# A change to a kernel

A Trainium2 kernel in Tile for eight cores. Each change is traced through the code before it is run; then its result is given, and at the end why.

## The inputs

From the reference program:

~~~python
kernel_name = 'mk_macaron_d1_jaxref_r4_28c420'
~~~

The reference program's inputs, by name, type and shape, before any split over the cores:

~~~text
L0_attn_x: bfloat16 [1, 4096, 256]
L0_attn_Wk: bfloat16 [256, 256]
L0_attn_Wq: bfloat16 [256, 256]
L0_attn_Wv: bfloat16 [256, 256]
L0_attn_Wo: bfloat16 [256, 256]
L0_attn_bo: bfloat16 [256]
L0_attn_kln_g: bfloat16 [16]
L0_attn_kln_b: bfloat16 [16]
L0_attn_qln_g: bfloat16 [16]
L0_attn_qln_b: bfloat16 [16]
L0_ffn_base_W: bfloat16 [256, 256]
L0_ffn_base_b: bfloat16 [256]
L0_ffn_shared_A: bfloat16 [16, 256]
L0_ffn_shared_B: bfloat16 [256, 16]
L0_ffn_routed_A: bfloat16 [6, 16, 256]
L0_ffn_routed_B: bfloat16 [6, 256, 16]
L0_ffn_router_W: bfloat16 [6, 256]
L0_ffn_router_b: bfloat16 [6]
~~~

## The kernel

This version passes the check below. Parts that the changes do not touch are left out, as marked.

~~~python
import concourse.bass as bass
import concourse.tile as tile
from concourse import mybir
F32 = mybir.dt.float32
F16 = mybir.dt.float16
BF16 = mybir.dt.bfloat16
I32 = mybir.dt.int32
U32 = mybir.dt.uint32
ALU = mybir.AluOpType
ACTF = mybir.ActivationFunctionType
AX = mybir.AxisListType
GROUP = [list(range(8))]
EPS = 1e-5
ONES2 = 1.0 + 16256.0 / 8388608.0
def input_shard_spec():
    return {}
def kernel(tc, ins, outs):
    nc = tc.nc
    out = outs[0]
    x = ins["L0_attn_x"]
    pid = nc.sync.partition_id()
    with (
# ... lines 23 to 25 left out
        tc.psum_pool(name="ps", bufs=1) as ps,
    ):
        MB = ps.tile([128, 512], F32, name="MB")
        ACC = ps.tile([128, 512], F32, name="ACC")
        def b16(bank):
            return bank.bitcast(BF16)
        x_in = cp.tile([128, 4, 256], BF16, name="x_in")
        xv = x.rearrange("o (g c p) d -> (o c) p g d", g=4, c=8)
        nc.sync.dma_start(out=x_in[:, 0:2, :], in_=xv[bass.ds(pid, 1), :, 0:2, :].rearrange("o p g d -> (o p) g d"))
        baseW = cp.tile([128, 2, 256], BF16, name="baseW")
        ext = cp.tile([128, 256], BF16, name="ext")
        nc.sync.dma_start(out=ext[0:96, :], in_=ins["L0_ffn_routed_A"].rearrange("e r i -> (e r) i"))
        bnat = cp.tile([128, 2, 113], BF16, name="bnat")
        ball = cp.tile([128, 256], BF16, name="ball")
        rb = cp.tile([128, 6], BF16, name="rb")
        wqkv = cp.tile([128, 3, 2, 256], BF16, name="wqkv")
        lnp = cp.tile([128, 4, 16], BF16, name="lnp")
        lncol = cp.tile([16, 4], BF16, name="lncol")
        wo = cp.tile([128, 2, 256], BF16, name="wo")
        bob = cp.tile([128, 256], BF16, name="bob")
# ... lines 46 to 64 left out
        epsc = cp.tile([128, 1], F32, name="epsc")
        nc.vector.memset(epsc[:], EPS)
        tiny = cp.tile([128, 1], F32, name="tiny")
        nc.vector.memset(tiny[:], 1e-30)
        mhalf = cp.tile([128, 1], F32, name="mhalf")
        nc.vector.memset(mhalf[:], -0.5)
        ebase = cp.tile([128, 10], F32, name="ebase")
        nc.vector.memset(ebase[:], 2.718281828459045)
        hw = [cp.tile([128, 113], BF16, name=f"hw{i}") for i in range(4)]
        lgp = [cp.tile([128, 16], F32, name=f"lgp{i}") for i in range(4)]
        for i in range(4):
            nc.vector.memset(lgp[i][:, 6:8], -3.0e38)
        denw = cp.tile([128, 10], F32, name="denw")
        nc.vector.memset(denw[:, 0:8], 1e-6)
        nc.vector.memset(denw[:, 8:10], 1.0)
        ident = cp.tile([128, 128], BF16, name="ident")
# ... lines 81 to 83 left out
        iota6 = cp.tile([128, 6], F32, name="iota6")
        nc.gpsimd.iota(iota6[:], pattern=[[1, 6]], base=0, channel_multiplier=0,
                       allow_small_or_imprecise_dtypes=True)
        perm = cp.tile([128, 2, 4, 16], BF16, name="perm")
# ... lines 88 to 90 left out
        cent = cp.tile([128, 2, 4, 16], BF16, name="cent")
# ... lines 92 to 97 left out
        vones = cp.tile([128, 4, 4, 8], BF16, name="vones")
# ... lines 99 to 106 left out
        sel = cp.tile([32, 4, 8, 16], BF16, name="sel")
# ... lines 108 to 110 left out
        tile16 = cp.tile([16, 8, 16], BF16, name="tile16")
# ... lines 112 to 114 left out
        rqk = [cp.tile([64, 8, 3, 128], BF16, name=f"rqk{i}") for i in range(4)]
        rqk2 = [cp.tile([128, 8, 2, 128], BF16, name=f"rqkb{i}") for i in range(4)]
        sqk = [cp.tile([128, 2, 3, 128], BF16, name=f"sqk{i}") for i in range(4)]
        vaug = [cp.tile([128, 8, 2, 32], BF16, name=f"vaug{i}") for i in range(4)]
        for i in range(4):
            nc.gpsimd.memset(rqk[i][:, :, 1:3, :].bitcast(F32), ONES2)
        wrhs = cp.tile([128, 2, 374], BF16, name="wrhs")
        def prep_base_pe():
            for oc in range(2):
                for ic in range(2):
                    nc.tensor.matmul(T[0][:, 256 * ic + 128 * oc:256 * ic + 128 * oc + 128],
                                     baseW[:, oc, 128 * ic:128 * ic + 128], ident[:], start=True, stop=True)
        def prep_ext_pe():
            for ic in range(2):
                nc.tensor.matmul(T[1][:, 118 * ic:118 * ic + 118], ext[0:118, 128 * ic:128 * ic + 128],
                                 ident[0:118, 0:118], start=True, stop=True)
        def prep_b_pe():
            for oc in range(2):
                nc.tensor.matmul(T[2][0:113, 128 * oc:128 * oc + 128], bnat[:, oc, :], ident[:],
                                 start=True, stop=True)
        serial = iter(range(1000))
        def small(shape, dt=F32):
            return cp.tile(shape, dt, name=f"small{next(serial)}")
        class Norm:
            def __init__(self, dst, src, use_act, std=None):
                self.d, self.s, self.act, self.std = dst, src, use_act, std
                self.lv, self.rs = small([128, 1]), small([128, 1])
                self.st, self.mv = small([128, 6]), small([128, 2])
            def stats(self):
                for step in self.steps().values():
                    step()
            def steps(self):
                v, a, p = nc.vector, nc.scalar, nc.gpsimd
                r = {"bn": lambda: v.bn_stats(self.st[:], self.s), "ag": lambda: v.bn_aggr(self.mv[:], self.st[:])}
                if self.std is not None:
                    r["sub"] = lambda: v.tensor_scalar(self.d, self.s, self.mv[:, 0:1], None, ALU.subtract)
                if self.act:
                    r["ln"] = lambda: a.activation(self.lv[:], self.mv[:, 1:2], ACTF.Ln, bias=epsc[:])
                    r["rs"] = lambda: a.activation(self.rs[:], self.lv[:], ACTF.Exp, scale=-0.5)
                    if self.std is not None:
                        r["sd"] = lambda: a.activation(self.std, self.lv[:], ACTF.Exp, scale=0.5)
                else:
                    r["ln"] = lambda: v.tensor_scalar(self.lv[:], self.mv[:, 1:2], EPS, None, ALU.add)
                    r["rs"] = lambda: p.tensor_tensor(self.rs[:], self.lv[:], mhalf[:], ALU.pow)
                    if self.std is not None:
                        r["sd"] = lambda: p.tensor_tensor(self.std, self.lv[:], self.rs[:], ALU.mult)
                return r
            def apply(self):
                nc.vector.tensor_scalar(self.d, self.s, self.mv[:, 0:1], self.rs[:], ALU.subtract, ALU.mult)
        class Gate:
            def __init__(self, i, pm, use_act, norm):
                self.norm = norm
                self.i, self.pm, self.act, self.lg = i, pm, use_act, lgp[i]
                self.ix, self.ex, self.dx = small([128, 8], U32), small([128, 10]), small([128, 10])
                self.oh, self.ohs = small([128, 2, 6]), small([128, 6])
                self.nm, self.zz = small([128, 7]), small([128, 1])
            def select(self):
                for step in self.select_steps():
                    step()
            def weigh(self):
                for step in self.weigh_steps():
                    step()
# ... lines 177 to 182 left out
                def expo():
                    if self.act:
                        nc.scalar.activation(ex[:], ex[:], ACTF.Exp)
                    else:
                        nc.gpsimd.tensor_tensor(ex[:], ebase[:], ex[:], ALU.pow)
# ... lines 188 to 193 left out
            def weigh_steps(self):
                ex, nm, zz, v = self.ex, self.nm, self.zz, nc.vector
                yield lambda: v.tensor_tensor_reduce(self.dx[:], ex[:], denw[:], 1.0, 0.0, ALU.mult, ALU.add, nm[:, 6:7])
                yield lambda: v.tensor_tensor(nm[:, 0:6], self.ohs[:], ex[:, 0:6], ALU.mult)
                yield lambda: v.reciprocal(zz[:], nm[:, 6:7])
                yield lambda: v.scalar_tensor_tensor(
                    hw[self.i][:, 0:112].rearrange("p (e r) -> p e r", r=16),
                    self.pm[:, 0:112].rearrange("p (e r) -> p e r", r=16), zz[:],
                    nm[:].unsqueeze(2).to_broadcast([128, 7, 16]), ALU.mult, ALU.mult)
        x1 = [cp.tile([128, 256], F32, name=f"x1_{g}") for g in range(4)]
        x1b = [cp.tile([128, 256], F32, name=f"x1b_{g}") for g in range(4)]
        x2T = [cp.tile([128, 2, 128], BF16, name=f"x2T_{i}") for i in range(4)]
        class Ffn:
            def __init__(self, g, src, dst, use_act, tag):
                self.g, self.src, self.dst, self.act = g, src, dst, use_act
                self.xh = cp.tile([128, 256], BF16, name=f"xh{tag}{g}")
                self.xhT = cp.tile([128, 2, 128], BF16, name=f"xhT{tag}{g}")
                self.hT = cp.tile([128, 128], BF16, name=f"hT{tag}{g}")
                self.part = cp.tile([128, 256], F32, name=f"part{tag}{g}")
            def norm(self):
                self.n = Norm(self.xh[:], self.src, self.act, hw[self.g][:, 112:113])
                return self.n
            def stats(self):
                self.norm().stats()
            def tr_in(self, banks, engs):
                transpose2(self.xh, self.xhT, banks, engs)
            def mm(self, pm, parts=((256, 374), (0, 256))):
                self.pm = pm
                for lo, hi in parts:
                    for ic in range(2):
                        nc.tensor.matmul(pm[:, lo:hi], self.xhT[:, ic, :], wrhs[:, ic, lo:hi],
                                         start=(ic == 0), stop=(ic == 1))
                if parts[0][0]:
                    self.gate = Gate(self.g, pm[:, 256:374], self.act, self.n)
            def partial(self):
                nc.vector.scalar_tensor_tensor(self.part[:], self.pm[:, 0:256], self.n.rs[:], self.src,
                                               ALU.mult, ALU.add)
            def tr_h(self, bank, eng):
                nc.tensor.transpose(bank[0:113, :], hw[self.g][:], ident[:])
                self.copy_h(bank, eng)
            def copy_h(self, bank, eng):
                eng(self.hT[0:113, :], bank[0:113, :])
            def lora(self, bank):
                own = bank is not None
                dst = bank if own else self.pm[:, 0:256]
                self.lora_mm(dst, own)
                self.finish(dst, own)
            def lora_mm(self, dst, own):
                nc.tensor.matmul(dst, self.hT[0:113, :], ball[0:113, :], start=own, stop=True, skip_group_check=not own)
            def finish(self, dst, own):
                nc.vector.scalar_tensor_tensor(self.dst, dst, self.n.rs[:], self.part[:] if own else self.src,
                                               ALU.mult, ALU.add)
        class Plan:
            def __init__(self):
                self.tasks, self.end = {}, {}
            def add(self, name, eng, dur, deps, fn, rank, at=0.0):
                self.tasks[name] = (eng, dur, deps, fn, rank, at)
# ... lines 251 to 275 left out
            def start(self, name):
                return self.end[name][0] - self.tasks[name][1] if name in self.end else 1e9
            def rest(self):
                names = [n for t, n in self.order]
                while names and names[-1][0] in "SX":
                    names.pop()
                self.exps = sum(n[0] == "X" for n in names)
                return names
            def emit(self, until):
                for e in [e for e in self.order if e[0] < until and e[1][0] not in "SX"]:
                    self.order.remove(e)
                    self.tasks[e[1]][3]()
        def transpose2(src, dst, banks, engs, what=(1, 1)):
            for ic in range(2):
                if what[0]:
                    to = banks[ic] if len(banks) == 2 else banks[0][:, 128 * ic:128 * ic + 128]
                    nc.tensor.transpose(to[:, 0:128], src[:, 128 * ic:128 * ic + 128], ident[:])
            if not what[1]:
                return
            if len(banks) == 2:
                for ic in range(2):
                    engs[ic](dst[:, ic, :], banks[ic][:, 0:128])
            else:
                engs[0](dst[:], banks[0].rearrange("p (c k) -> p c k", c=2))
        wqT = cp.tile([128, 3, 2, 2, 2, 64], BF16, name="wqT")
        gb = cp.tile([128, 4], F32, name="gb")
        def prep_qkv_pe(t):
            bank = T[(1, 0, 2)[t]]
            rhs = cent if t < 2 else perm
            for kc in range(2):
                for ic in range(2):
                    nc.tensor.matmul(bank[:, 256 * ic + 128 * kc:256 * ic + 128 * kc + 128],
                                     wqkv[:, t, kc, 128 * ic:128 * ic + 128],
                                     rhs[:].rearrange("p h s d -> p (h s d)"), start=True, stop=True)
        def prep_qkv_copy(t, ic):
            bank = T[(1, 0, 2)[t]]
            srcv = bank[:, 256 * ic:256 * ic + 256].rearrange("p (k h s) -> p h k s", k=2, h=2)
            nc.scalar.copy(wqT[:, t, ic, :, :, :], srcv)
        def prep_gb_pe():
            nc.tensor.matmul(MB[:, 0:4], tile16[:].rearrange("p s d -> p (s d)"), lncol[:], start=True, stop=True)
        def prep_gb():
            nc.vector.tensor_scalar(gb[:], MB[:, 0:4], 0.25, None, ALU.mult)
        flag = cp.tile([1, 1], I32, name="flag")
        bt = cp.tile([128, 2, 2, 16], F32, name="bt")
        bs = cp.tile([128, 8], F32, name="bs")
        negu = cp.tile([128, 1], F32, name="negu")
# ... lines 322 to 331 left out
            def norms():
                v.tensor_reduce(bs[:, 1:3], flat[:, 1:3, :], axis=AX.X, op=ALU.add)
            def bound_roots():
                nc.scalar.activation(bs[:, 4:6], bs[:, 1:3], ACTF.Ln, bias=tiny[:])
                nc.scalar.activation(bs[:, 4:6], bs[:, 4:6], ACTF.Exp, scale=0.5)
# ... lines 337 to 342 left out
        def weave(*gens):
            gens = list(gens)
            while gens:
                for a in list(gens):
                    step = next(a, None)
                    if step is None:
                        gens.remove(a)
                    else:
                        step()
        def fill(i):
            nc.vector.tensor_scalar(rqk[i][:, :, 0, :], rqk[i][:, :, 1, :], negu[0:64, :], -1.0 / 256, ALU.mult,
                                    ALU.mult)
        class Qkv:
            def __init__(self, g, q, k, v, var, bc):
                self.g, self.b, self.var, self.bc = g, (q, k, v), var, bc
                self.sq = wp.tile([128, 2, 256], BF16, name="sq")
                self.lv = wp.tile([32, 128], F32, name="lv")
                self.rstd = wp.tile([32, 128], F16, name="rstd")
                self.qc = wp.tile([128, 2, 256], F32, name="qc")
            def mm(self, t):
                for h in range(2):
                    for ic in range(2):
                        nc.tensor.matmul(self.b[t][:, 128 * h:128 * h + 128],
                                         wqT[:, t, ic, h, :, :].rearrange("p k s -> p (k s)"), x2T[self.g][:, ic, :],
                                         start=(ic == 0), stop=(ic == 1))
            def sq_act(self, t):
                nc.scalar.activation(self.sq[:, t, :], self.b[t], ACTF.Square)
            def copy(self, t):
                nc.vector.tensor_copy(self.qc[:, t, :], self.b[t])
            def sq_dve(self, t):
                nc.vector.tensor_tensor(self.sq[:, t, :], self.qc[:, t, :], self.qc[:, t, :], ALU.mult)
            def copy_v(self, eng):
                eng(sqk[self.g][:, :, 2, :], self.b[2].rearrange("p (h n) -> p h n", h=2))
            def sum_sq(self, t, first=0):
                for h in range(2):
                    j = 2 * t + h
                    nc.tensor.matmul(self.var, vones[:, j, :, :].rearrange("p a b -> p (a b)"),
                                     self.sq[:, t, 128 * h:128 * h + 128], start=(t == first and h == 0), stop=(t != first and h == 1))
            def rs(self):
                nc.scalar.activation(self.lv[:], self.var, ACTF.Ln, bias=epsc[0:32, :])
                nc.scalar.activation(self.rstd[:], self.lv[:], ACTF.Exp, scale=-0.5)
            def spread(self, t):
                for h in range(2):
                    j = 2 * t + h
                    nc.tensor.matmul(self.bc[:, 128 * j:128 * j + 128], sel[:, j, :, :].rearrange("p s d -> p (s d)"),
                                     self.rstd[:], start=True, stop=True)
            def scale(self, t):
                nc.vector.scalar_tensor_tensor(sqk[self.g][:, :, t, :],
                                               self.qc[:, t, :].rearrange("p (h n) -> p h n", h=2),
                                               gb[:, 2 * t:2 * t + 1],
                                               self.bc[:, 256 * t:256 * t + 256].rearrange("p (h n) -> p h n", h=2),
                                               ALU.mult, ALU.mult)
            def shift(self, t, on_act):
                dst = sqk[self.g][:, :, t, :]
                if on_act:
                    nc.scalar.activation(dst, dst, ACTF.Identity, bias=gb[:, 2 * t + 1:2 * t + 2])
                else:
                    nc.vector.tensor_scalar(dst, dst, gb[:, 2 * t + 1:2 * t + 2], None, ALU.add)
        def exchange_qkv(g):
            with tc.collective(replica_groups=GROUP, shared_outs=[rqk[g][:]], sems=1, stream="main") as cc:
                (s0,) = cc.sems
                n0 = 0
                for h in range(2):
                    n0 += cc.remote_dma_broadcast_einops(
                        rqk[g][32 * h:32 * h + 16, :, :, :].rearrange("d r t n -> d r (t n)"),
                        sqk[g][:, h, :, :].rearrange("p t n -> p (t n)"),
                        remote_sem=s0, rearrange="R (S d) f -> S d R f", sizes={"S": 8})
                cc.wait_inc(s0, n0, acquire=[rqk[g][:]])
        def vprep(g, bank):
            V = b16(bank)[:, 0:512].rearrange("p (j d) -> p j d", j=8)
            for r in range(8):
                nc.tensor.transpose(V[:, r, :], rqk[g][:, r, 2, :], ident[0:64, 0:64])
            nc.vector.tensor_copy(vaug[g][:], V.rearrange("p j (h d) -> p j h d", h=2))
        def true_max(g, bank):
            band = cp.tile([128, 15 * 128], BF16, name=f"band{g}")
            nc.gpsimd.memset(band[:], 0.0)
            nc.gpsimd.affine_select(out=band[:], in_=band[:], pattern=[[-1, 15 * 128]], compare_op=ALU.is_ge,
                                    fill=-3.0e38, base=7 * 128, channel_multiplier=1)
            maxs = cp.tile([128, 2, 8], F32, name=f"maxs{g}")
            mx8 = cp.tile([128, 8], F32, name=f"mx8{g}")
            qh = cp.tile([64, 128], BF16, name=f"qh{g}")
            sm = cp.tile([128, 512], F32, name=f"sm{g}")
            for h in range(2):
                with tc.For_i(0, 8) as r:
                    ps_s = bank
                    nc.vector.tensor_copy(
                        qh[32 * h:32 * h + 16, :],
                        rqk[g][32 * h:32 * h + 16, bass.ds(r, 1), 0, :].rearrange("p o n -> p (o n)"))
                    for kg in range(2 * g + 2):
                        kgg, r0 = kg // 2, 4 * (kg % 2)
                        nc.tensor.matmul(ps_s[:], qh[32 * h:32 * h + 16, :],
                                         rqk[kgg][32 * h:32 * h + 16, r0:r0 + 4, 1, :],
                                         start=True, stop=True, tile_position=(32 * h, 0))
                        if kgg < g:
                            nc.vector.tensor_reduce(mx8[:, kg:kg + 1], ps_s[:], axis=AX.X, op=ALU.max)
                        else:
                            nc.vector.tensor_tensor(
                                sm[:], ps_s[:], band[:, bass.ds((7 + r0 - r) * 128, 512)], ALU.add)
                            nc.vector.tensor_reduce(mx8[:, kg:kg + 1], sm[:], axis=AX.X, op=ALU.max)
                    nc.vector.tensor_reduce(maxs[:, h, bass.ds(r, 1)], mx8[:, 0:2 * g + 2], axis=AX.X, op=ALU.max)
            neg = cp.tile([128, 16], BF16, name=f"neg{g}")
            nc.vector.tensor_scalar(neg[:], maxs[:].rearrange("p a r -> p (a r)"), -1.0 / 16, None, ALU.mult)
            nt = b16(bank[:])[0:16, 0:128]
            nc.tensor.transpose(nt, neg[:], ident[:])
            ns = cp.tile([16, 128], BF16, name=f"ns{g}")
            nc.vector.tensor_copy(ns[:], nt)
            nd = nc.dram_tensor(f"negd{g}", [16, 128], BF16)
            nc.sync.dma_start(out=nd[:, :], in_=ns[:])
            for h in range(2):
                nc.sync.dma_start(out=rqk[g][32 * h + 16:32 * h + 32, :, 0, :],
                                  in_=nd[8 * h:8 * h + 8, :].partition_broadcast(16))
        repeated, now = {}, [0]
        def guard(g, bank):
            with tc.If(unsafe == 1, preferred_fallthrough_block=False):
                true_max(g, bank)
            repeated[g] = now[0] + 3
            nc.sync.dma_start(out=rqk2[g][64:128, :, :, :], in_=rqk[g][:, :, 0:2, :])
        woT = cp.tile([128, 2, 256], BF16, name="woT")
        wop = cp.tile([128, 2, 2, 8, 16], BF16, name="wop")
        def prep_wo():
            for fc in range(2):
                nc.gpsimd.tensor_copy(wop[:, fc, :, :, :], wo[:, fc, :].rearrange("p (r h d) -> p h r d", r=8, h=2))
        def prep_wo_pe(bank):
            for fc in range(2):
                for h in range(2):
                    nc.tensor.matmul(bank[:, 256 * h + 128 * fc:256 * h + 128 * fc + 128],
                                     wop[:, fc, h, :, :].rearrange("p r d -> p (r d)"), ident[:],
                                     start=True, stop=True)
            nc.vector.tensor_copy(woT[:], bank.rearrange("p (h o) -> p h o", h=2))
        def qap(m, h, lo, w, rep):
            g, r0 = m // 2, 4 * (m % 2)
            src, p = (rqk2[g], 64 + 32 * h) if rep else (rqk[g], 32 * h)
            return src[p:p + 32, r0 + lo:r0 + lo + w, 0, :]
        def kap(b, h, rep):
            g, r = b // 8, b % 8
            src, p = (rqk2[g], 64 + 32 * h) if rep else (rqk[g], 32 * h)
            return src[p:p + 32, r, 1, :]
        def vap(b, h):
            return vaug[b // 8][:, b % 8, h, :]
        chunks = []
        for m in range(8):
            d = 4 * m
            D = [[(m, h, d, 0, 4)] for h in range(2)]
            E = [[(m, h, d + 1, 1, 3), (m, h, d + 3, 3, 1)] for h in range(2)]
            Hf = [[(m, h, d + 2, 2, 2)] for h in range(2)]
            full = [[(m, h, b, 0, 4)] for b in range(d) for h in range(2)]
            chunks += [D + Hf[:1], E + Hf[1:]]
            twos = -len(full) % 3
            cut = len(full) - 2 * twos
            chunks += [full[i:i + 3] for i in range(0, cut, 3)] + [full[i:i + 2] for i in range(cut, len(full), 2)]
        accs = {}
        osend = [cp.tile([64, 1024], BF16, name=f"osend{i}") for i in range(4)]
        orcv = [cp.tile([128, 4, 128], BF16, name=f"orcv{i}") for i in range(4)]
        done_count = {m: 0 for m in range(8)}
        started = set()
        def halves_of(lo, w):
            res = []
            for half in range(2):
                a, b = max(lo, 2 * half), min(lo + w, 2 * half + 2)
                if a < b:
                    res.append((half, a - 2 * half, a - lo, b - a))
            return res
        total = {m: sum(len(halves_of(lo, w)) for c in chunks for bank in c for (mm, h, b, lo, w) in bank if mm == m)
                 for m in range(8)}
        def do_s(n):
            now[0] = n
            S = S_[n % 2]
            widths = []
            used = {0: 0, 1: 0}
            for i, bank in enumerate(chunks[n]):
# ... lines 513 to 516 left out
                for (m, h, b, lo, w) in bank:
                    nc.tensor.matmul(S[:, i, o:o + 128 * w], kap(b, h, rep), qap(m, h, lo, w, rep),
                                     start=True, stop=True, tile_position=((64 if rep else 0) + 32 * h, 0))
                    o += 128 * w
                widths.append(o)
            return widths
        def do_exp(n, widths):
            S = S_[n % 2]
            P = ppool.tile([128, 1536], BF16, name="P")
            off = sum(widths)
            nc.scalar.activation(P[:, 0:off], S[:].rearrange("p a b -> p (a b)")[:, 0:off], ACTF.Exp)
            offs, o = [], 0
            for bank in chunks[n]:
# ... lines 530 to 533 left out
            for cls in (0, 384):
                mine = [f for f in offs if f % 512 == cls]
                if mine:
                    k = len(mine)
                    blk = P[:].rearrange("p (a b) -> p a b", b=512)[:, mine[0] // 512:mine[0] // 512 + k, cls:cls + 128]
                    nc.gpsimd.affine_select(out=blk, in_=blk, pattern=[[0, k], [1, 128]], compare_op=ALU.is_ge,
                                            fill=0.0, base=0, channel_multiplier=-1)
            return P
        def do_av(n, P):
            o = 0
            for bank in chunks[n]:
                for (m, h, b, lo, w) in bank:
                    if m not in accs:
                        a = ACC[:, 256 * (m % 2):256 * (m % 2) + 256]
                        accs[m] = (a, MB[:, 0:256] if m == 7 and not bg else a)
                    for (half, c0, po_, hwid) in halves_of(lo, w):
                        cg = h + 2 * half
                        first = (m, cg) not in started
                        started.add((m, cg))
                        done_count[m] += 1
                        nc.tensor.matmul(accs[m][half][32 * cg:32 * cg + 32, 128 * c0:128 * c0 + 128 * hwid], vap(b, h),
                                         P[:, o + 128 * po_:o + 128 * (po_ + hwid)], start=first,
                                         stop=(done_count[m] > total[m] - 4),
                                         tile_position=(0, 32 * cg), skip_group_check=True)
                    o += 128 * w
                    if done_count[m] == total[m]:
                        finish_m(m)
        def finish_m(m):
            g, half = m // 2, m % 2
            a = accs[m]
            for q in range(2):
                (nc.scalar.copy if m == 7 and q else nc.vector.tensor_copy)(
                    osend[g][:, 512 * half + 256 * q:512 * half + 256 * q + 256], a[q][64 * q:64 * q + 64, :])
            if half:
                bg.append([1, tail(g), False])
        xs = [cp.tile([128, 256], BF16, name=f"xs{g}") for g in range(4)]
        xg = [cp.tile([128, 8, 256], BF16, name=f"xg{g}") for g in range(4)]
        turns = ["second", "front2", "front3", "tail0", "tail1", "tail2", "tail3"]
        def claim(who):
            while turns[0] != who:
                yield 1, False
        def release():
            turns.pop(0)
        def tail(g):
            last = g == 3
            dve, act = nc.vector.tensor_copy, nc.scalar.copy
            nc.gpsimd.tensor_tensor(x1b[g][:], x1[g][:], bob[:], ALU.add)
            with tc.collective(replica_groups=GROUP, shared_outs=[orcv[g][:]], sems=1, stream="main") as cc:
                (s,) = cc.sems
                n = cc.remote_dma_broadcast_einops(
                    orcv[g][:], osend[g][:], remote_sem=s,
                    rearrange="R (q d) (S n) -> S (R d) q n", sizes={"S": 8, "d": 16})
                cc.wait_inc(s, n, acquire=[orcv[g][:]])
            yield 3, False
            yield from claim(f"tail{g}")
            ov = orcv[g][:].rearrange("p (h o) n -> p h o n", o=2)
            on = wp.tile([128, 2, 128], BF16, name="on")
            rl = wp.tile([128, 2, 128], F32, name="rl")
            if last:
                nc.scalar.activation(rl[:], ov[:, :, 1, :], ACTF.Ln)
                nc.scalar.activation(rl[:], rl[:], ACTF.Exp, scale=-1.0)
            else:
                nc.vector.reciprocal(rl[:], ov[:, :, 1, :])
            nc.vector.tensor_tensor(on[:], ov[:, :, 0, :], rl[:], ALU.mult)
            yield 2, False
            po = MB[:, 0:256]
            for h in range(2):
                nc.tensor.matmul(po, on[:, h, :], woT[:, h, :], start=(h == 0), stop=(h == 1))
            x2 = wp.tile([128, 256], F32, name="x2")
            nc.vector.tensor_tensor(x2[:], po, x1b[g][:], ALU.add)
            f = Ffn(g, x2[:], xs[g][:], last, "b")
            f.stats()
            yield 2, True
            if last:
                f.tr_in([b16(MB[:])[:, 0:128], b16(ACC[:])[:, 0:128]], [dve, act])
            else:
                f.tr_in([b16(MB[:])[:, 0:256]], [dve])
            yield from rest(f)
            release()
            parts = 2 if last else 1
            w = 128 // parts
            ov = out.rearrange("o (g r p) d -> g p (o r) d", g=4, r=8)[g]
            with tc.collective(replica_groups=GROUP, shared_outs=[xg[g][:]], sems=parts, stream="main") as cc:
                ns = [cc.remote_dma_broadcast_einops(xg[g][w * j:w * j + w, :, :], xs[g][w * j:w * j + w, :],
                                                     remote_sem=cc.sems[j], repeat="R p f -> S p R f")
                      for j in range(parts)]
                for j in range(parts):
                    cc.wait_inc(cc.sems[j], ns[j], acquire=[xg[g][w * j:w * j + w, :, :]])
            for j in range(parts):
                (nc.sync, nc.scalar)[j].dma_start(out=ov[w * j:w * j + w, :, :], in_=xg[g][w * j:w * j + w, :, :])
        def rest(f):
            yield 1, False
            f.mm(MB[:])
            f.gate.select()
            yield 2, True
            f.gate.weigh()
            f.partial()
            yield 2, True
            last = f.act
            f.tr_h(b16(ACC[:] if last else MB[:])[:, 0:128], nc.scalar.copy if last else nc.vector.tensor_copy)
            yield 1, True
            f.lora(MB[:, 0:256])
            yield 1, True
        bg = []
        def pump(pe_busy):
            for item in list(bg):
                item[0] -= 1
                while item[0] <= 0 and not (pe_busy and not item[2]):
                    try:
                        item[0], item[2] = next(item[1])
                    except StopIteration:
                        bg.remove(item)
                        break
        def second_piece():
            prep_wo()
            release()
            yield 1, True
        def front(g):
            dve = nc.vector.tensor_copy
            f = ffns[g]
            yield from claim(f"front{g}")
            if g == 3:
                yield from rest(f)
            n2 = Norm(xh2[g][:], x1[g][:], False)
            n2.stats()
            fill(g)
            yield 2, True
            n2.apply()
            yield 1, True
            transpose2(xh2[g], x2T[g], [b16(MB[:])[:, 0:256]], [dve])
            yield 1, False
            q = Qkv(g, MB[:, 0:256], MB[:, 256:512], MB[:, 0:256], MB[0:32, 256:384], MB[:])
            q.mm(0)
            q.mm(1)
            for t in range(2):
                q.copy(t)
            for t in range(2):
                q.sq_dve(t)
            yield 2, False
            q.mm(2)
            q.sum_sq(0)
            q.sum_sq(1)
            q.copy_v(dve)
            yield 1, True
            q.rs()
            yield 1, False
            for t in range(2):
                q.spread(t)
            for t in range(2):
                q.scale(t)
                q.shift(t, False)
            yield 1, True
            exchange_qkv(g)
            if g == 2:
                yield 1, True
                ffns[3].stats()
                yield 2, False
                ffns[3].tr_in([b16(MB[:])[:, 0:256]], [dve])
                yield 1, True
            else:
                yield 2, False
                prep_wo_pe(MB[:])
                yield 1, True
            guard(g, MB)
            yield 1, False
            vprep(g, MB[:])
            release()
        with tc.manual_schedule():
            with tc.psum_pool(name="p1", bufs=1) as p1:
                T = [p1.tile([128, 512], F32, name=f"T{i}") for i in range(6)]
                act, dve = nc.scalar.copy, nc.vector.tensor_copy
                ffns = [Ffn(g, x_in[:, g, :], x1[g][:], g < 3, "a") for g in range(4)]
                f2 = ffns[2]
                xh2 = [cp.tile([128, 256], BF16, name=f"xh2_{g}") for g in range(4)]
                t3, t4, mb = b16(T[3][:]), b16(T[4][:]), b16(MB[:])
                plan = Plan()
                add = plan.add
                add("base.pe", "pe", 0.43, [], prep_base_pe, 0, 11.2)
                add("ext.pe", "pe", 0.2, [], prep_ext_pe, 0, 12.8)
                add("ext", "dve", 0.31, ["ext.pe"],
                    lambda: dve(wrhs[:, :, 256:374], T[1][:, 0:236].rearrange("p (c o) -> p c o", c=2)), 0)
                add("base", "act", 0.48, ["base.pe"],
                    lambda: nc.scalar.mul(wrhs[:, :, 0:256], T[0][:].rearrange("p (c o) -> p c o", c=2), 0.5), 0.5, 13.4)
                add("b.pe", "pe", 0.21, [], prep_b_pe, 0.5, 15.3)
                add("b", "act", 0.26, ["b.pe"], lambda: nc.scalar.mul(ball[0:113, :], T[2][0:113, 0:256], 0.5), 0.5)
                for t in range(3):
                    w = ("ext", "base", "b")[t]
                    add(f"w{t}.pe", "pe", 0.43, [w], lambda t=t: prep_qkv_pe(t), 1.2, 14.6 + 0.4 * t)
                    for ic in range(2):
                        add(f"w{t}.{ic}", "act", 0.26, [f"w{t}.pe"], lambda t=t, ic=ic: prep_qkv_copy(t, ic), 1.2)
                add("gb.pe", "pe", 0.05, [], prep_gb_pe, 1.1, 20.0)
                add("gb", "dve", 0.07, ["gb.pe"], prep_gb, 1.1)
                prev = []
# ... lines 727 to 732 left out
                def ffn_front(g, rank, at, tr, pm, after, pm_after):
                    f = ffns[g]
                    n = f.norm()
                    st = n.steps()
                    a = f"f{g}."
                    add(a + "bn", "dve", 0.34, [], st["bn"], rank, at)
                    add(a + "ag", "dve", 0.08, [a + "bn"], st["ag"], rank)
                    add(a + "sub", "dve", 0.2, [a + "ag"], st["sub"], rank)
                    add(a + "ln", "act", 0.19, [a + "ag"], st["ln"], rank)
                    add(a + "rs", "act", 0.1, [a + "ln"], st["rs"], rank)
                    add(a + "sd", "act", 0.1, [a + "rs"], st["sd"], rank + 0.1)
                    add(a + "tr.pe", "pe", 0.21, [a + "sub"] + after,
                        lambda: transpose2(f.xh, f.xhT, [tr], [act], (1, 0)), rank)
                    add(a + "tr", "act", 0.26, [a + "tr.pe"],
                        lambda: transpose2(f.xh, f.xhT, [tr], [act], (0, 1)), rank)
                    gate_steps(g, rank, pm, pm_after)
                def gate_steps(g, rank, pm, pm_after):
                    f, a = ffns[g], f"f{g}."
                    add(a + "mmL", "pe", 0.2, [a + "tr", "ext"] + pm_after, lambda: f.mm(pm, ((256, 374),)), rank)
                    prev, k = [a + "mmL", a + "rs"], 0
                    gate = {}
                    def step(kind, k):
                        if kind not in gate:
                            gate[kind] = list(getattr(f.gate, kind)())
                        gate[kind][k]()
                    for kind, seq in (("select_steps", (("lg", "dve", 0.14), ("mx", "dve", 0.08), ("ex", "dve", 0.13),
                                                        ("xp", "act", 0.1), ("ix", "dve", 0.08), ("oh", "dve", 0.08),
# ... lines 760 to 762 left out
                        for k, (nm, eng, dur) in enumerate(seq):
# ... lines 764 to 767 left out
                            prev = [a + nm]
                    add(a + "mmB", "pe", 0.43, [a + "lg", "base"], lambda: f.mm(pm, ((0, 256),)), rank)
                def ffn_back(g, rank, tr, tr_eng):
                    f = ffns[g]
                    a = f"f{g}."
                    n2 = Norm(xh2[g][:], x1[g][:], True)
                    st = n2.steps()
                    add(a + "h.pe", "pe", 0.11, [a + "hw", a + "sd"], lambda: nc.tensor.transpose(tr[0:113, 0:128], hw[g][:], ident[:]),
                        rank)
                    add(a + "h", "act", 0.16, [a + "h.pe"], lambda: f.copy_h(tr[:, 0:128], act), rank)
                    add(a + "lora", "pe", 0.21, [a + "h", "b"], lambda: f.lora_mm(f.pm[:, 0:256], False), rank)
                    add(a + "x1", "dve", 0.4, [a + "lora"], lambda: f.finish(f.pm[:, 0:256], False), rank)
                    add(a + "bn2", "dve", 0.34, [a + "x1"], st["bn"], rank)
                    add(a + "ag2", "dve", 0.08, [a + "bn2"], st["ag"], rank)
                    add(a + "ln2", "act", 0.19, [a + "ag2"], st["ln"], rank)
                    add(a + "rs2", "act", 0.1, [a + "ln2"], st["rs"], rank)
                    add(a + "ap", "dve", 0.32, [a + "rs2"], n2.apply, rank)
                    add(a + "to.pe", "pe", 0.21, [a + "ap"],
# ... lines 786 to 788 left out
                def qkv(g, rank, q, banks):
# ... lines 790 to 801 left out
                    add(a + "sc0", "dve", 0.4, [a + "b0", a + "b1", "gb"], lambda: q.scale(0), rank)
                    add(a + "sc1", "dve", 0.4, [a + "b1", "gb", a + "c1"], lambda: q.scale(1), rank)
                    if g:
                        add(a + "sh0", "dve", 0.2, [a + "sc0"], lambda: q.shift(0, False), rank)
                    else:
                        add(a + "sh0", "act", 0.4, [a + "sc0"], lambda: q.shift(0, True), rank)
                    add(a + "sh1", "dve", 0.2, [a + "sc1"], lambda: q.shift(1, False), rank)
                    add(a + "cv", "dve" if g else "act", 0.33, [a + "m2"], lambda: q.copy_v(dve if g else act), rank + 0.05)
                    add(a + "xch", "pool", 1.6, [a + "sh0", a + "sh1", a + "cv", f"fill{g}"], lambda: exchange_qkv(g), rank)
                q0 = Qkv(0, T[0][:, 0:256], T[1][:, 0:256], T[2][:, 0:256], T[3][0:32, 0:128], T[5][:])
                q1 = Qkv(1, MB[:, 0:256], ACC[:, 0:256], MB[:, 256:512], ACC[0:32, 256:384], MB[:])
                ffn_front(0, 0, 12.23, t3[:, 0:256], T[5][:], [], [])
                ffn_front(1, 1, 12.23, t4[:, 0:256], ACC[:], [], [])
                n = f2.norm()
                st = n.steps()
                prev = []
                for nm, eng, dur in (("bn", "dve", 0.34), ("ag", "dve", 0.08), ("sub", "dve", 0.2), ("ln", "act", 0.19),
                                     ("rs", "act", 0.1), ("sd", "act", 0.1)):
                    add("f2." + nm, eng, dur, prev, st[nm], 2, 14.5)
                    prev = ["f2." + nm]
                add("f2.tr.pe", "pe", 0.21, ["f2.sub", "f1.tr"],
                    lambda: transpose2(f2.xh, f2.xhT, [t4[:, 256:512]], [act], (1, 0)), 2)
                add("f2.tr", "act", 0.26, ["f2.tr.pe"],
                    lambda: transpose2(f2.xh, f2.xhT, [t4[:, 256:512]], [act], (0, 1)), 2)
                gate_steps(2, 2, T[3][:], ["f0.rs3"])
                add("f2.pt", "dve", 0.4, ["f2.mmB", "f2.hw"], f2.partial, 2)
                add("f2.h.pe", "pe", 0.11, ["f2.hw", "f2.sd", "f1.sh1"],
                    lambda: nc.tensor.transpose(mb[0:113, 0:128], hw[2][:], ident[:]), 1)
                add("f2.h", "dve", 0.16, ["f2.h.pe"], lambda: f2.copy_h(mb[:, 0:128], dve), 1)
                add("f2.lora", "pe", 0.21, ["f2.h", "b"], lambda: f2.lora_mm(MB[:, 0:256], True), 1)
                add("f2.x1", "dve", 0.4, ["f2.lora", "f2.pt"], lambda: f2.finish(MB[:, 0:256], True), 1)
                ffn_back(0, 0, t3[:, 0:256], "dve")
                ffn_back(1, 1, t4[:, 0:256], "act")
                qkv(0, 0, q0, [["w1.1"], ["w0.1"], ["w2.1"], [], ["f0.x1"]])
                qkv(1, 1, q1, [["gb"], ["f1.x1"], ["f1.s0"], ["f1.c1"], ["f1.c1", "f1.cv"]])
                add("f0.vp", "pe", 0.5, ["S1", "f1.s0"], lambda: vprep(0, MB), 1)
                add("f1.land", "dma", 1.0, ["f1.xch"], lambda: None, 1)
                add("f1.gd", "pe", 0.5, ["f1.land"], lambda: guard(1, MB), 1)
                add("f1.vp", "pe", 0.5, ["f1.gd", "f2.x1", "S8"], lambda: vprep(1, MB[:]), 1)
                first_of_2 = next(i for i, c in enumerate(chunks) if c[0][0][0] == 2)
                for k in range(10):
                    add(f"S{k}", "pe", 1.5 if k == 0 else 0.55 if k < 3 else 1.2,
                        ["f0.xch"] if k == 0 else [f"S{k - 1}"] + (["f2.hw", "f2.pt"] if k == 1 else ["f1.gd"] if k == first_of_2 else []) + ([f"X{k - 2}"] if k > 1 else []), lambda: None,
                        (1.5 if k > 2 else 0.5) if k > 1 else -1)
                    add(f"X{k}", "act", 1.15, [f"S{k}"], lambda: None, 1.5 if k > 1 else 0.5)
                plan.run()
                plan.emit(plan.start("S0"))
# ... lines 849 to 851 left out
                plan.emit(plan.end["f2.pt"][0])
            bg.append([1, second_piece(), False])
            bg.append([1, front(2), False])
            bg.append([1, front(3), False])
            pend = []
            with tc.psum_pool(name="p3", bufs=1, reuse_waits="tile") as p3:
                S_ = [p3.tile([128, 3, 512], F32, name=f"S3{i}") for i in range(2)]
                widths, ahead = {}, 0
                def av_pair():
                    for _ in range(2):
                        n, P = pend.pop(0)
                        do_av(n, P)
                        if chunks[n][-1][-1][0] != chunks[n + 1][0][0][0]:
                            break
                done = set()
                for name in plan.rest():
                    done.add(name)
                    if name[0] == "S":
                        widths[ahead] = do_s(ahead)
                        ahead += 1
                    elif name[0] == "X":
                        n = int(name[1:])
                        if len(pend) > (3 if "f1.sh1" in done else 4):
                            av_pair()
                        pend.append((n, do_exp(n, widths[n])))
                    else:
                        plan.tasks[name][3]()
                for n in range(plan.exps, len(chunks)):
                    if n >= ahead:
                        widths[n] = do_s(n)
                    pend.append((n, do_exp(n, widths[n])))
                    if len(pend) > 3 or (len(pend) > 2 and n == len(chunks) - 1):
                        av_pair()
                        pump(True)
                    else:
                        pump(False)
            for a in pend:
                do_av(*a)
            while bg:
                pump(False)
~~~

## The check

Each version is built for the chip and then run in the instruction-level simulator with its race detector on. The run must end, and the outputs must be finite and agree with the reference within bounds. A version can fail by a data race, a semaphore race, a deadlock, NaN or inf, wrong values, a read of memory that it has not written, or a refusal by the build. The simulator fills memory that was never written with NaN and refuses most reads of bytes that still belong to an earlier tile. Tile gives a tile its slot at its first write; tiles of one tag take their slots in the order in which the code first writes them, while other ready work may be reordered; a deadlock over slots is found when the kernel is built.

## Change 1, to the kernel above

~~~diff
--- before.py
+++ after.py
@@ -458,6 +458,9 @@
             repeated[g] = now[0] + 3
             nc.sync.dma_start(out=rqk2[g][64:128, :, :, :], in_=rqk[g][:, :, 0:2, :])
         woT = cp.tile([128, 2, 256], BF16, name="woT")
+        woTc = cp.tile([128, 2, 256], BF16, name="woTc")
+        wom = cp.tile([128, 2], F32, name="wom")
+        x1c = cp.tile([128, 256], F32, name="x1c")
         wop = cp.tile([128, 2, 2, 8, 16], BF16, name="wop")
         def prep_wo():
             for fc in range(2):
@@ -469,6 +472,16 @@
                                      wop[:, fc, h, :, :].rearrange("p r d -> p (r d)"), ident[:],
                                      start=True, stop=True)
             nc.vector.tensor_copy(woT[:], bank.rearrange("p (h o) -> p h o", h=2))
+        def center_wo():
+            nc.vector.tensor_reduce(wom[:], woT[:], axis=AX.X, op=ALU.add)
+            nc.vector.tensor_scalar(wom[:], wom[:], 1.0 / 256, None, ALU.mult)
+            for h in range(2):
+                nc.vector.tensor_scalar(woTc[:, h, :], woT[:, h, :], wom[:, h:h + 1], None, ALU.subtract)
+        def center_x1():
+            n = Norm(x1c[:], x1b[3][:], True, small([128, 1]))
+            st = n.steps()
+            for k in ("bn", "ag", "sub"):
+                st[k]()
         def qap(m, h, lo, w, rep):
             g, r0 = m // 2, 4 * (m % 2)
             src, p = (rqk2[g], 64 + 32 * h) if rep else (rqk[g], 32 * h)
@@ -577,40 +590,64 @@
         def tail(g):
             last = g == 3
             dve, act = nc.vector.tensor_copy, nc.scalar.copy
-            nc.gpsimd.tensor_tensor(x1b[g][:], x1[g][:], bob[:], ALU.add)
+            if not last:
+                nc.gpsimd.tensor_tensor(x1b[g][:], x1[g][:], bob[:], ALU.add)
             with tc.collective(replica_groups=GROUP, shared_outs=[orcv[g][:]], sems=1, stream="main") as cc:
                 (s,) = cc.sems
                 n = cc.remote_dma_broadcast_einops(
                     orcv[g][:], osend[g][:], remote_sem=s,
                     rearrange="R (q d) (S n) -> S (R d) q n", sizes={"S": 8, "d": 16})
                 cc.wait_inc(s, n, acquire=[orcv[g][:]])
+            if g == 2:
+                center_wo()
+            if g == 1:
+                center_x1()
             yield 3, False
             yield from claim(f"tail{g}")
             ov = orcv[g][:].rearrange("p (h o) n -> p h o n", o=2)
             on = wp.tile([128, 2, 128], BF16, name="on")
             rl = wp.tile([128, 2, 128], F32, name="rl")
+            x2 = wp.tile([128, 256], F32, name="x2")
+            f = Ffn(g, x2[:], xs[g][:], last, "b")
             if last:
-                nc.scalar.activation(rl[:], ov[:, :, 1, :], ACTF.Ln)
-                nc.scalar.activation(rl[:], rl[:], ACTF.Exp, scale=-1.0)
+                E = extra
+                nc.scalar.activation(rl[:, 0, :], ov[:, 0, 1, :], ACTF.Ln)
+                nc.scalar.activation(rl[:, 1, :], ov[:, 1, 1, :], ACTF.Ln)
+                for h in range(2):
+                    nc.scalar.activation(rl[:, h, :], rl[:, h, :], ACTF.Exp, scale=-1.0)
+                    nc.vector.tensor_tensor(on[:, h, :], ov[:, h, 0, :], rl[:, h, :], ALU.mult)
+                for bank, w in ((E[0], woTc), (E[1], woT)):
+                    for h in range(2):
+                        nc.tensor.matmul(bank[:, 0:256], on[:, h, :], w[:, h, :], start=(h == 0), stop=(h == 1))
+                nc.vector.tensor_tensor(f.xh[:], E[0][:, 0:256], x1c[:], ALU.add)
+                nc.vector.tensor_tensor(x2[:], E[1][:, 0:256], x1b[g][:], ALU.add)
+                st = f.norm().steps()
+                transpose2(f.xh, f.xhT, [b16(E[2][:])[:, 0:128], b16(E[3][:])[:, 0:128]], [act, dve], (1, 0))
+                st["bn"]()
+                act(f.xhT[:, 0, :], b16(E[2][:])[:, 0:128])
+                dve(f.xhT[:, 1, :], b16(E[3][:])[:, 0:128])
+                for k in ("ag", "ln", "rs", "sd"):
+                    st[k]()
+                f.mm(E[4][:])
+                f.gate.select()
+                f.gate.weigh()
+                f.tr_h(b16(E[5][:])[:, 0:128], act)
+                f.partial()
+                f.lora(MB[:, 0:256])
             else:
                 nc.vector.reciprocal(rl[:], ov[:, :, 1, :])
-            nc.vector.tensor_tensor(on[:], ov[:, :, 0, :], rl[:], ALU.mult)
-            yield 2, False
-            po = MB[:, 0:256]
-            for h in range(2):
-                nc.tensor.matmul(po, on[:, h, :], woT[:, h, :], start=(h == 0), stop=(h == 1))
-            x2 = wp.tile([128, 256], F32, name="x2")
-            nc.vector.tensor_tensor(x2[:], po, x1b[g][:], ALU.add)
-            f = Ffn(g, x2[:], xs[g][:], last, "b")
-            f.stats()
-            yield 2, True
-            if last:
-                f.tr_in([b16(MB[:])[:, 0:128], b16(ACC[:])[:, 0:128]], [dve, act])
-            else:
+                nc.vector.tensor_tensor(on[:], ov[:, :, 0, :], rl[:], ALU.mult)
+                yield 2, False
+                po = MB[:, 0:256]
+                for h in range(2):
+                    nc.tensor.matmul(po, on[:, h, :], woT[:, h, :], start=(h == 0), stop=(h == 1))
+                nc.vector.tensor_tensor(x2[:], po, x1b[g][:], ALU.add)
+                f.stats()
+                yield 2, True
                 f.tr_in([b16(MB[:])[:, 0:256]], [dve])
-            yield from rest(f)
+                yield from rest(f)
             release()
-            parts = 2 if last else 1
+            parts = 4 if last else 1
             w = 128 // parts
             ov = out.rearrange("o (g r p) d -> g p (o r) d", g=4, r=8)[g]
             with tc.collective(replica_groups=GROUP, shared_outs=[xg[g][:]], sems=parts, stream="main") as cc:
@@ -620,7 +657,7 @@
                 for j in range(parts):
                     cc.wait_inc(cc.sems[j], ns[j], acquire=[xg[g][w * j:w * j + w, :, :]])
             for j in range(parts):
-                (nc.sync, nc.scalar)[j].dma_start(out=ov[w * j:w * j + w, :, :], in_=xg[g][w * j:w * j + w, :, :])
+                (nc.sync, nc.scalar)[j % 2].dma_start(out=ov[w * j:w * j + w, :, :], in_=xg[g][w * j:w * j + w, :, :])
         def rest(f):
             yield 1, False
             f.mm(MB[:])
@@ -629,8 +666,7 @@
             f.gate.weigh()
             f.partial()
             yield 2, True
-            last = f.act
-            f.tr_h(b16(ACC[:] if last else MB[:])[:, 0:128], nc.scalar.copy if last else nc.vector.tensor_copy)
+            f.tr_h(b16(MB[:])[:, 0:128], nc.vector.tensor_copy)
             yield 1, True
             f.lora(MB[:, 0:256])
             yield 1, True
@@ -693,6 +729,7 @@
             else:
                 yield 2, False
                 prep_wo_pe(MB[:])
+                nc.gpsimd.tensor_tensor(x1b[g][:], x1[g][:], bob[:], ALU.add)
                 yield 1, True
             guard(g, MB)
             yield 1, False
@@ -887,5 +924,7 @@
                         pump(False)
             for a in pend:
                 do_av(*a)
-            while bg:
-                pump(False)
+            with tc.psum_pool(name="p4", bufs=1, reuse_waits="tile") as p4:
+                extra = [p4.tile([128, 512], F32, name=f"E{i}") for i in range(6)]
+                while bg:
+                    pump(False)
~~~

### Trace

**Step 1. Inventory of the diff.**
- Tiles `woTc`, `wom` and `x1c` are added to `cp`: 1024, 8 and 1024 bytes per partition, small growth.
- `center_wo` reads `woT` and writes `wom`, `woTc`. `center_x1` reads `x1b[3]` and writes `x1c` through a `Norm`.
- `tail`: the `x1b[g]` add is kept for g = 0, 1, 2 only. `center_wo()` is called at g == 2 and `center_x1()` at g == 1, both before the first yield.
- The last tail becomes one run without yields, using banks `E[0]` to `E[5]`, then `MB`.
- The last output exchange has `parts` 4, four semaphores, and DMA queues chosen by `j % 2`.
- `rest` always uses `MB` and the vector copy.
- `front(3)` now writes `x1b[3]` after `prep_wo_pe`.
- Pool `p4` takes six banks after `p3` closes.

**Step 2. PSUM space and the name `extra`.** `MB` and `ACC` are two banks. `p3` holds two tiles of `[128, 3, 512]` F32, six banks, and closes before `p4` opens with six tiles of one bank. The sum is 8 of 8 banks. `extra` is assigned before `while bg`, so it matters when tail(3) reaches `E = extra`. The last chunk stays in `pend` when the loop ends, because `av_pair` pops at most two of at least three. Thus `finish_m(7)` runs in `for a in pend`, and tail(3) first runs inside `p4`. This closes.

**Step 3. Operands of the last tail.** The vector adds read one PSUM operand each (`E[0]` with `x1c`, `E[1]` with `x1b`). The transposes write bf16 views of `E[2]` and `E[3]` and are evacuated by ScalarE and VectorE from different banks. `f.mm(E[4][:])` writes columns 256:374, then 0:256, each group beginning with its own start; the groups are sequential, columns disjoint, so a cleared bit of a finished group loses no data. `f.lora(MB[:, 0:256])` has `own` true, thus `start=True`, and `finish` adds `part`, written by `f.partial()` just before. `hw[3][:, 112:113]` comes from `sd`, called before `tr_h`. No illegal operand appears.

**Step 4. `rest` and the removed `last`.** `rest(f)` is now called from front(3), where `ffns[3]` has `use_act` equal to `g < 3`, false, and from tails 0 to 2, where `last` is false. Both took the `MB` and VectorE path already. The change is neutral.

**Step 5. Output parts.** w = 32: j = 0 covers 0:32, j = 1 32:64, j = 3 96:128. `sems=parts` gives four, one wait each, and `j % 2` stays inside the two-entry tuple. This closes on the printed lines.

**Step 6. Chunk indices.** Who has written `x1b[3]` when `center_x1` reads it? The counts come first. Each m adds 2 chunks plus its full ones.
- m = 0: 2 chunks, 0 to 1.
- m = 1: 8 full, `twos` 1, 2 + 1 = 3, so 5 chunks, 2 to 6.
- m = 2: 16 full, `twos` 2, 4 + 2 = 6, so 8 chunks, 7 to 14.
- m = 3: 24 full, 8 triples, so 10 chunks, 15 to 24.
- m = 4 has 13 chunks (25 to 37), m = 5 has 16 (38 to 53), and m = 6 starts at 54.

`finish_m(3)` appends `tail(1)` when chunk 24 is popped. `len(pend) > 3` lets at most three later chunks queue behind it, so this is n about 27. The item is `[1, tail(1), False]`. The busy pump of that iteration brings it to 0 without running it, and a following non-busy pump runs the first step, n about 28 to 29. That step has no `claim` before it: it emits the collective and then `if g == 1: center_x1()`.

**Step 7. When front(3) writes `x1b[3]`.** `pump` advances a generator by one yield at a time, since every yielded count is at least 1. front(3) first waits for `claim("front3")`, released only by front(2).

front(2) starts at pump 1 at the earliest. Its yields are 2, 1, 1, 2, 1, 1, 1, then 1, 2, 1, 1, a total of 14, so its release is no earlier than pump 15.

front(3) then yields 1, 2, 2, 1, 1 in `rest`, then 2, 1, 1, 2, 1, 1, 1, then 2 before `prep_wo_pe(MB[:])`. That is 18. The new line `nc.gpsimd.tensor_tensor(x1b[g][:], x1[g][:], bob[:], ALU.add)` is emitted no earlier than pump 33.

Pumps begin at n = `plan.exps`. The body of `run` is left out, so the exact value is not known, but it is at most 10. With 10, pump 33 is n = 42; with 8, n = 40; even with 0, n = 32. The read sits at n about 28 to 29. It comes first for every value.

**Step 8. Could another line supply the data?** `x1b[3]` is written under that name only by that front(3) line, as `if not last:` drops the tail's write for g = 3. The value is not even computable then: `x1[3]` is written by `ffns[3]`'s `finish` inside front(3)'s `rest`, also later. The whole block stands in `tc.manual_schedule()`. Dependencies are taken from the traced order, so an earlier read gets no edge from a later write; the later write merely becomes a write after read. `bn_stats` on `x1b[3][:]` therefore reads a tile with no first write, hence with no data. The bytes would be NaN fill.

**Step 9. The sibling `center_wo`.** tail(2) first runs after chunk 53 is popped, n about 56 or later. `woT` is written by `prep_wo_pe` in front(3), before its `guard`. The S matmuls of chunk 54 read `rqk[3]`, which needs front(3)'s exchange, and by step 7's pace `prep_wo_pe` falls in the forties. No comparable early read is seen. The bodies call legal per-partition scalars.

**Step 10. Weighing.** Spaces, operands and the four-way output close. The early read of `x1b[3]` by `center_x1` in tail(1) is certain on every schedule, since it is fixed by trace order. It is met about a dozen chunks before the tile's only write. A refusal during the build, or NaN reported further on, are the alternative ways it could be named; the most direct is a read of memory that was never written. The forecast is failure by that read.

Verdict before the run: it reads memory that it has not written, or goes out of bounds (chance of passing: 4 in 100).

### Result

The version read memory that it had not written, or went out of bounds.

~~~text
concourse.bass_interp.WorkerFailure: Worker process crashed during simulation: 1 (exit code 1), 2 (exit code 1), 3 (exit code 1), 4 (exit code 1), 5 (exit code 1), 6 (exit code 1), 7 (exit code 1), 8 (exit code 1)
Worker 1 raised RuntimeError: Attempt to read data for sbuf tensor x1b_3_230 (id: 61) accessed memory that's uninitialized
(The other workers' errors are in this exception's `raised`, and on stderr.)
~~~

## Trying a fix

Steps 6 to 8 found it: `x1b_3_230` is `x1b[3]`, read by `center_x1()` in `tail(1)` before `front(3)` writes it. The preparation must follow that write. `center_wo()` also relies only on pump counts, so both calls move behind their producers in `front(3)`.

~~~diff
--- before.py
+++ after.py
@@ -599,8 +599,4 @@
                     rearrange="R (q d) (S n) -> S (R d) q n", sizes={"S": 8, "d": 16})
                 cc.wait_inc(s, n, acquire=[orcv[g][:]])
-            if g == 2:
-                center_wo()
-            if g == 1:
-                center_x1()
             yield 3, False
             yield from claim(f"tail{g}")
@@ -731,4 +727,6 @@
                 prep_wo_pe(MB[:])
                 nc.gpsimd.tensor_tensor(x1b[g][:], x1[g][:], bob[:], ALU.add)
+                center_wo()
+                center_x1()
                 yield 1, True
             guard(g, MB)
~~~

`front(3)` finishes `x1[3]` in `rest`, then writes `woT` and `x1b[3]`, so both helpers now read written tiles, and `tail(3)` uses their results much later. No tile or bank is added. What remains is what the early crash could hide: the six banks of `p4`, four semaphores in the last exchange, and the accuracy of the centred sum. The printed lines show no fault in these. Chance of passing: 84 in 100.

The patched version passed the check.

The run confirms that with both calls behind the writes in `front(3)` the kernel passes; it was not run on a chip. The patch cures the fault by trace order and keeps the centring. It gives up centring in the tails: that VectorE work now stands before `guard(g, MB)` in `front(3)`. Moving `center_wo()` was not tested alone, and no run showed its old place failing. No further printed place needs mending.

## Why change 1 failed

The rule is that a VectorE read of a tile, such as `bn_stats` here, needs an earlier write of its bytes in the traced order; here the pump counts put the read first. It comes from the check, which refuses such a read of memory never written. Before the change each tail wrote its own `x1b[g]` in its first step and read it only behind its own claim.

A chip (not run) would be harmed by the code: stale bytes become `x1c`, which is added into `f.xh` of the last tail, and `center_x1` is not repeated.

The trace in hindsight. Steps 6 and 7 decided it; the counts (2, 5, 8, 10, 13, 16 chunks; 14, 18, pump 33) recount correctly. The n that they give for the read, 28 to 29, is late: chunks 7 to 24 are popped in pairs, so chunk 24 goes with chunk 23 at n = 26 and the read is at n = 27, which only widens the gap. Step 1 is false in "one run without yields": the last tail keeps `yield 3, False` and its `claim`; only the part after them lacks yields. Step 8's "also later" for `x1[3]` rests on where pumping starts, which the left-out `run` sets, and the finding does not need it. The first result bears out step 8's assumption that the traced order gives the read no edge from the later write, and settles step 10's choice between build refusal, NaN and unwritten read. Step 9's view of `center_wo` in `tail(2)` stays untested: the failing run stopped at `x1b[3]`, and the patched version has the call in `front(3)`.

To carry over. When a change moves a tile's only write into one hand-pumped generator and adds a reader in another, count the pumps to both, and look for a turn or claim that forces the write first.
